# Deformable convolution block, self-attention and pooled mixture of experts over images

A Trainium2 kernel in raw Bass, and a series of changes to it. Each change is traced through the code, then its result is given.

The kernel walks eight images in tiles of 128 tokens, and every engine but GpSimd follows the same `walk` so that one image's convolution block overlaps attention on the image before it and pooling on the one before that. The GpSimd queue gathers deformable samples, the tensor engine fills eight PSUM tensors, and the scalar and vector engines evacuate them, with intermediate tokens and routing weights kept in DRAM. After the walk, 64 experts run in a pipeline: the sync queue loads weights into four slots, `hidden` and `output` do the matmuls, and `bias` and `collect` read the results from PSUM. The expert outputs are gathered into `eo`, and a last loop combines them with the routing weights and the residual. Counting semaphores, some seeded before the loops, order every hand-over between engines and DMAs.

## The inputs

The reference program's inputs, by name, type and shape:

~~~text
x: float32 [8, 56, 56, 128]
L0_conv_w_in: float32 [128, 128]
L0_conv_b_in: float32 [128]
L0_conv_dw_w: float32 [128, 1, 3, 3]
L0_conv_dw_b: float32 [128]
L0_conv_bn_g: float32 [128]
L0_conv_bn_b: float32 [128]
L0_conv_bn_m: float32 [128]
L0_conv_bn_v: float32 [128]
L0_conv_w_off: float32 [128, 72]
L0_conv_b_off: float32 [72]
L0_conv_w_msk: float32 [128, 36]
L0_conv_b_msk: float32 [36]
L0_conv_w_out: float32 [128, 128]
L0_conv_b_out: float32 [128]
L0_conv_ln1_g: float32 [128]
L0_conv_ln1_b: float32 [128]
L0_conv_w_fc1: float32 [128, 512]
L0_conv_b_fc1: float32 [512]
L0_conv_w_fc2: float32 [512, 128]
L0_conv_b_fc2: float32 [128]
L0_conv_ln2_g: float32 [128]
L0_conv_ln2_b: float32 [128]
L0_conv_gamma1: float32 [128]
L0_conv_gamma2: float32 [128]
L1_ffn_gate_w: float32 [64, 128]
L1_ffn_gate_b: float32 [64]
L1_ffn_weight1: float32 [64, 129, 512]
L1_ffn_weight2: float32 [64, 513, 128]
~~~

## The kernel

This version passes the check below. Parts that the changes do not touch are left out, as marked.

~~~python
from contextlib import ExitStack
import numpy as np
import concourse.bass as bass
from concourse import mybir
ALU = mybir.AluOpType
ACT = mybir.ActivationFunctionType
AX = mybir.AxisListType
F32 = mybir.dt.float32
I32 = mybir.dt.int32
NI, HH, WW, C = 8, 56, 56, 128
GR, PT = 4, 9
CG = C // GR
GP = GR * PT
L = HH * WW
TT = 128
NT = -(-L // TT)
LP = NT * TT
TAIL = L - (NT - 1) * TT
RS = 3
NR = 20
WP = WW + 2
HP = RS * NR
PX, PY = WP - 1, RS * NR
TMAX = WP - 1.0
XR = 6 * WP // 3
NE, FF, EF = 64, 512, 512
KT = 4
NG = -(-NT // KT)
SHIFT = 64.0
EPS = 1e-5
RG = 5
NC_OUT = NT // RG
(M_XB, M_MUL, M_Y, M_YT, M_ST1, M_AG1, M_Z1, M_ZA1, M_X1, M_X1T, M_X1B, M_ST2, M_AG2, M_Z2,
 M_ZA2, M_T, M_ST3, M_AG3, M_RSM, M_ZN, M_V, M_ZT) = range(1, 23)
M_N = 22
P_YT, P_OUT, P_X1T, P_FC1, P_FC2, P_ZT = range(1, 7)
P_N = 6
(F_RC, F_T2, F_ST, F_AG, F_Z2) = range(1, 6)
F_N = 5
(I_CC, I_MX, I_SUB, I_RI, I_RF, I_GT, I_FL, I_FM, I_FR, I_OM, I_TI, I_IDX, I_SM, I_RC, I_MK, I_WY,
 I_W) = range(1, 18)
I_N = 17
R_M8, R_NM, R_MR, R_RC, R_MP = range(1, 6)
R_N = 5
LOW = -3.0e38
NL = NT + 1
HP2 = GP // 2
NW = 4
class Step:
    def __init__(self, m, par, u, k):
        self.m, self.par, self.u, self.k = m, par, u, k
        self.n = m * 2 + par
        self.t = u * 2 + k
        self.slot = (par + k) % 2
    def tile(self, ahead=0):
        return self.m * (2 * NT) + self.u * 2 + (NT * (self.par + ahead) + self.k)
    def rows(self, ahead=0):
        return self.m * (2 * NR) + self.u * 2 + (NR * (self.par + ahead) + self.k)
    def gathers(self, last):
        per_pair = NT * GP - (GP - HP2)
        tiles = (NT * self.par + self.k) // 2 + 1
        lasts = (self.par > self.slot) + last
        return self.m * per_pair + self.u * GP + (tiles * GP - lasts * (GP - HP2))
def walk(eng, step, image_end, pool_image, rows_placed=None, two_placed=None, before_last=None):
    def phase(m, par, A, B, D, P):
        with eng.Fori(0, NR // 2) as u:
            for k in range(2):
                step(Step(m, par, u, k), A, B, D, A, False)
        if P:
            pool_image(Step(m, par, NR // 2, 0))
        with eng.Fori(NR // 2, NT // 2) as u:
            for k in range(2):
                step(Step(m, par, u, k), A, B, D, False, False)
        s = Step(m, par, NT // 2, 0)
        step(s, A, B, D, False, True)
        if D:
            image_end(s)
    with eng.Fori(0, NR // 2) as u:
        for k in range(2):
            step(Step(-1, 1, u, k), False, False, False, True, False)
    if rows_placed:
        rows_placed()
    for k in range(2):
        step(Step(-1, 1, 0, k), True, False, False, False, False)
    if two_placed:
        two_placed()
    with eng.Fori(1, NT // 2) as u:
        for k in range(2):
            step(Step(-1, 1, u, k), True, False, False, False, False)
    step(Step(-1, 1, NT // 2, 0), True, False, False, False, True)
    phase(0, 0, True, True, False, False)
    phase(0, 1, True, True, True, False)
    with eng.Fori(1, NI // 2 - 1) as m:
        phase(m, 0, True, True, True, True)
        phase(m, 1, True, True, True, True)
    phase(NI // 2 - 1, 0, True, True, True, True)
    phase(NI // 2 - 1, 1, False, True, True, True)
    if before_last:
        before_last()
    phase(NI // 2, 0, False, False, True, True)
    pool_image(Step(NI // 2, 1, 0, 0))
def hybrid(nc, xpad, xtok, padmask, coords, w_in, b_in, taps, chan, w_om, place, b_om, w_out, b_out, affine,
           w_fc1, b_fc1, w_fc2, b_fc2, gate_wt, gate_b, w1, b1, w2, keep, out):
    ctx = ExitStack()
    with ctx:
        def sb(name, shape, dt=F32):
            return ctx.enter_context(nc.sbuf_tensor(name, shape, dt))
        def psum(name):
            return ctx.enter_context(nc.psum_tensor(name, [128, 512], F32))
        def sem(name):
            return ctx.enter_context(nc.semaphore(name))
        table = [nc.dram_tensor(f"table{b}", [GR * PX * PY, 4 * CG], F32).ap() for b in range(2)]
        t_dram = nc.dram_tensor("t_dram", [NI * LP, C], F32).ap()
        t2_dram = nc.dram_tensor("t2_dram", [NI * LP, C], F32).ap()
        z2_dram = nc.dram_tensor("z2_dram", [NI * LP, C], F32).ap()
        mp_dram = nc.dram_tensor("mp_dram", [NI * NC_OUT * NE, RG * TT], F32).ap()
        table_v = [t.rearrange("(g x y) c -> x g (y c)", g=GR, x=PX) for t in table]
        ident = sb("ident", [128, 128])
        ones = sb("ones", [1, 128])
        nshift = sb("nshift", [128, 1])
        w_in_s = sb("w_in_s", [C, C])
        b_in_s = sb("b_in_s", [1, C])
        taps_s = sb("taps_s", [C, PT])
        chan_s = sb("chan_s", [C, 5])
        bn = sb("bn", [C, 4])
        w_om_s = sb("w_om_s", [C, 4 * GP])
        place_s = sb("place_s", [3, 4 * GP])
        b_om_s = sb("b_om_s", [1, 4 * GP])
        w_out_s = sb("w_out_s", [C, C])
        b_out_s = sb("b_out_s", [1, C])
        aff_s = sb("aff_s", [128, 6, C])
# ... lines 132 to 182 left out
        E = sb("E", [128, 2, KT * TT])
# ... lines 184 to 198 left out
        pooled = sb("pooled", [C, NI, NE])
        b1_s = sb("b1_s", [128, EF // 128, NE])
        ehb = sb("ehb", [128, 2, EF // 128, NI])
        b2_s = sb("b2_s", [NE, C])
        eh = sb("eh", [128, 2, EF // 128, NI])
        ps_s = [psum("ps_s0"), psum("ps_s1")]
        ps_o = psum("ps_o")
        ps_f = psum("ps_f")
        ps_a = psum("ps_a")
        ps_x = [psum("ps_x0"), psum("ps_x1")]
        ps_c = psum("ps_c")
        s_const = sem("s_const")
# ... lines 211 to 254 left out
        s_mpT = sem("s_mpT")
        s_mpTc = sem("s_mpTc")
        s_pool = sem("s_pool")
        s_pr = sem("s_pr")
        s_prT = sem("s_prT")
        s_mpsc = sem("s_mpsc")
        s_pooled = sem("s_pooled")
        s_half = sem("s_half")
        s_z2Tc = sem("s_z2Tc")
        s_w = [sem(f"s_w{i}") for i in range(NW)]
        s_eh = sem("s_eh")
        s_ehb = sem("s_ehb")
        s_ehg = sem("s_ehg")
        s_eo = sem("s_eo")
        s_eoc = sem("s_eoc")
        s_eT = sem("s_eT")
        s_eTc = sem("s_eTc")
        s_fl = [sem(f"s_fl{i}") for i in range(NW)]
        s_comb = sem("s_comb")
        s_res = sem("s_res")
        s_outst = [sem(f"s_outst{i}") for i in range(NW)]
        NCONST, PREP = 19, 9
        b2_row = w2.rearrange("(e d) h -> e d h", e=NE)[:, EF, :]
        w1_v = w1.rearrange("(e d) h -> e d h", e=NE)
        w2_v = w2.rearrange("(e d) h -> e d h", e=NE)
        spare = V1[:, 0].rearrange("p t c -> p (t c)")
        w1_s = spare[:, 0:NW * EF].rearrange("p (k h) -> p k h", k=NW)
        eoT = spare[:, NW * EF:NW * EF + NI * NE].rearrange("p (n e) -> p n e", n=NI)
        w2_s = zT[:, 0, 0:NW * EF].rearrange("p (k a c) -> p k a c", k=NW, c=C)
        eo = zT[0:NE, 0, NW * EF:NW * EF + NI * C].rearrange("p (n c) -> p n c", n=NI)
        RC = RG * C
        flat = gat[:].rearrange("p s a b c -> p (s a b c)")
        part = [flat[:, 3 * RC * i:3 * RC * (i + 1)] for i in range(NW)]
        t2c = [f[:, 0:RC].rearrange("p (a c) -> p a c", a=RG) for f in part]
        res = [f[:, RC:2 * RC].rearrange("p (a c) -> p a c", a=RG) for f in part]
        mpc = [f[0:NE, 2 * RC:3 * RC] for f in part]
        def hold(eng):
            eng.sem_inc(s_held, 1)
        block = ctx.enter_context(nc.Block())
        @block.sync
        def _(sp):
            for dst, src in ((w_in_s[:], w_in), (b_in_s[:], b_in), (taps_s[:], taps), (chan_s[:], chan),
                             (w_om_s[:], w_om), (place_s[:], place), (b_om_s[:], b_om), (w_out_s[:], w_out),
# ... lines 298 to 301 left out
                sp.dma_start(dst, src).then_inc(s_const, 16)
            sp.sem_inc(s_mpst, 16)
            sp.sem_inc(s_patchfree, 1)
            sp.sem_inc(s_tfree, 1)
            sp.sem_inc(s_t2free, 1)
            def step(s, A, B, D, rows, last):
                if rows:
# ... lines 309 to 313 left out
                    sp.wait_ge(s_pst, (r + 1) * 16)
                    sp.sem_inc(s_patchfree, 1)
                if B:
                    i = s.tile()
# ... lines 318 to 320 left out
                    sp.wait_ge(s_tst, (i + 1) * 16)
                    sp.sem_inc(s_tfree, 1)
                if D:
                    i = s.tile(-1)
# ... lines 325 to 328 left out
                    sp.wait_ge(s_t2st, (i + 1) * 32)
                    sp.sem_inc(s_t2free, 1)
            def pool_image(s):
                i = s.n - 2
                z2_v = z2_dram.rearrange("(n c a p) d -> n c p a d", n=NI, c=NC_OUT, p=TT)
                for c in range(NC_OUT):
                    if c:
                        sp.wait_ge(s_zc, i * (16 * NC_OUT) + 16 * c)
                        hold(sp)
                    sp.wait_ge(s_pool, i * NC_OUT + c + 1)
                    hold(sp)
                    sp.dma_start(zc[:, c % 2], z2_v[bass.ds(i, 1), c].rearrange("o p a d -> (o p) a d"))\
                        .then_inc(s_zc, 16)
            def image_end(s):
                i = s.n - 1
                mp_v = mp_dram.rearrange("(n c e) l -> n e c l", c=NC_OUT, e=NE)
                sp.wait_ge(s_mpsc, i + 1)
                hold(sp)
                sp.dma_start(mp_v[bass.ds(i, 1)].rearrange("o e c l -> (o e) c l"),
                             picked[:].rearrange("e (c l) -> e c l", c=NC_OUT)).then_inc(s_mpst, 16)
            def load_expert(e, k):
                sp.dma_start(w1_s[:, k, :], w1_v[bass.ds(e, 1), 0:C, :].rearrange("o p h -> (o p) h"))\
                    .then_inc(s_w[k], 16)
                sp.dma_start(w2_s[:, k], w2_v[bass.ds(e, 1), 0:EF, :]
                             .rearrange("o (a p) c -> p (o a) c", p=128)).then_inc(s_w[k], 16)
            def first_experts():
                sp.wait_ge(s_PV, (NI - 1) * NT * NG)
                for k in range(NW):
                    load_expert(k, k)
            walk(sp, step, image_end, pool_image, before_last=first_experts)
            with sp.Fori(1, NE // NW) as u:
                for k in range(NW):
                    sp.wait_ge(s_eoc, u * NW + (k - 1))
                    hold(sp)
                    load_expert(u * NW + k, k)
            out_v = out.rearrange("(n l) d -> n l d", n=NI)
            with sp.Fori(0, 2) as m:
                for q in range(NW * NC_OUT):
                    n, c, k = m * (NI // 2) + q // NC_OUT, q % NC_OUT, q % NW
                    full = RG if c < NC_OUT - 1 else RG - 1
                    sp.wait_ge(s_res, m * (NW * NC_OUT) + q + 3)
                    hold(sp)
                    sp.dma_start(out_v[bass.ds(n, 1), c * RG * TT:(c * RG + full) * TT, :]
                                 .rearrange("o (a p) d -> p (o a) d", p=TT), res[k][:, 0:full, :])\
                        .then_inc(s_outst[k], 16)
                    if full < RG:
                        sp.dma_start(out_v[bass.ds(n, 1), (NT - 1) * TT:L, :].rearrange("o p d -> (o p) d"),
                                     res[k][0:TAIL, RG - 1, :]).then_inc(s_outst[k], 16)
            for k in range(NW):
                sp.wait_ge(s_outst[k], 2 * 16 * (NC_OUT + 1) + 16)
        @block.gpsimd
        def _(pool):
            pool.memset(ident[:], 0.0).then_inc(s_prepp, 1)
            pool.wait_ge(s_prepp, 1)
            pool.affine_select(out=ident[:], in_=ident[:], compare_op=ALU.not_equal, fill=1.0, base=0,
                               pattern=[[-1, 128]], channel_multiplier=1).then_inc(s_prepp, 1)
            def tile(s, samples):
                k = s.slot
                pool.wait_ge(s_pub, s.tile() + 1)
                hold(pool)
                for j in range(samples):
                    pool.indirect_dma_start(gat[:, k, j].rearrange("p a c -> p (a c)"), None, table[s.par],
                                            bass.IndirectOffsetOnAxis(ap=idx_now[:, k, j:j + 1], axis=0))\
                        .then_inc(s_gat[k], 16)
            with pool.Fori(0, NI // 2) as m:
                for par in range(2):
                    with pool.Fori(0, NT // 2) as u:
                        for k in range(2):
                            tile(Step(m, par, u, k), GP)
                    tile(Step(m, par, NT // 2, 0), HP2)
        @block.tensor
        def _(pe):
# ... lines 401 to 403 left out
            def row_step(s, A):
                r, i, k = s.rows(1), s.tile(1), s.k
# ... lines 406 to 408 left out
                for j in range(3):
                    last = pe.transpose(ps_a[:, j * XR:(j + 1) * XR], xrow[:, k, j, :], ident[0:XR, 0:XR])
                last.then_inc(s_xtr, 1)
                pe.wait_ge(s_xT, r + 1)
                for h in range(2):
                    for j in range(2):
                        for dx in range(2):
                            row = 2 * h + j
                            o = ps_x[h][0:PX, (2 * j + dx) * C:(2 * j + dx + 1) * C]
                            pe.matmul(o, xT[:, row, dx:dx + PX], w_in_s[:], start=True, stop=False)
                            last = pe.matmul(o, prow[0:1, k, row * WP + dx:row * WP + dx + PX], b_in_s[:],
                                             start=False, stop=True)
                    last.then_inc(s_xp, 1)
            def offsets(s, rows):
                i = s.tile(1)
                pe.wait_ge(s_hTs, i + 1)
                pe.wait_ge(s_co, i * 16 + 16)
                if not rows:
                    pe.wait_ge(s_offfree, i + 1)
                o = ps_a[:, 3 * XR:3 * XR + 4 * GP]
                pe.matmul(o, hTs[:], w_om_s[:], start=True, stop=False)
                pe.matmul(o, co[:, s.slot ^ 1, :], place_s[:], start=False, stop=True).then_inc(s_off, 1)
            def scores(s, g):
                b, i = 1 - s.par, s.tile(-1)
                if g >= 2:
                    pe.wait_ge(s_E, i * NG + g - 1)
                for j in range(g * KT, min(g * KT + KT, NT)):
                    last = pe.matmul(ps_s[g % 2][:, (j % KT) * TT:(j % KT + 1) * TT],
                                     zT[:, b, j * TT:(j + 1) * TT], zT[:, b, bass.ds(s.t * TT, TT)],
                                     start=True, stop=True)
                last.then_inc(s_S, 1)
            def values(s, g):
                b, i = 1 - s.par, s.tile(-1)
                if g == 0:
                    pe.wait_ge(s_fin, i * F_N + F_T2)
                pe.wait_ge(s_E, i * NG + g + 1)
                for j in range(g * KT, min(g * KT + KT, NT)):
                    last = pe.matmul(ps_o[:, 0:C + 1], E[:, g % 2, (j % KT) * TT:(j % KT + 1) * TT],
                                     V1[:, b, j, :], start=(j == 0), stop=(j == NT - 1))
                last.then_inc(s_PV, 1)
            def project(s):
                i, q = s.tile(), ps_c
                pe.wait_ge(s_mlp, i * M_N + M_YT)
                pe.matmul(q[:, TT:TT + C], yT[:], w_out_s[:], start=True, stop=False)
                pe.matmul(q[:, TT:TT + C], ones[:], b_out_s[:], start=False, stop=True).then_inc(s_mlp_pe, 1)
            def transpose(s, src, at, after):
                pe.wait_ge(s_mlp, s.tile() * M_N + after)
                pe.transpose(ps_c[:, at * TT:(at + 1) * TT], src[:], ident[:]).then_inc(s_mlp_pe, 1)
            def mlp_in(s):
                pe.wait_ge(s_mlp, s.tile() * M_N + M_X1T)
                for f in range(FF // 128):
                    o = ps_c[:, f * TT:(f + 1) * TT]
                    pe.matmul(o, w_fc1_s[:, f * 128:(f + 1) * 128], x1T[:], start=True, stop=False)
                    last = pe.matmul(o, b_fc1_s[:, f * 128:(f + 1) * 128], ones[:], start=False, stop=True)
                last.then_inc(s_mlp_pe, 1)
            def mlp_out(s):
                pe.wait_ge(s_gelu, s.tile() + 1)
                q = ps_c[:, 0:C]
                for f in range(FF // 128):
                    pe.matmul(q, hs[:, f * TT:(f + 1) * TT], w_fc2_s[:, f, :], start=(f == 0), stop=False)
                pe.matmul(q, ones[:], b_fc2_s[:], start=False, stop=True).then_inc(s_mlp_pe, 1)
            def router_logits(i, j):
                pe.wait_ge(s_fin, i * F_N + F_Z2)
                pe.wait_ge(s_lgc, j + 1)
                pe.transpose(ps_f[:, 0:TT], z2[:], ident[:]).then_inc(s_z2T, 1)
                pe.wait_ge(s_z2Tc, j + 1)
                o = ps_f[0:NE, TT:2 * TT]
                pe.matmul(o, gate_w_s[:], z2T[:], start=True, stop=False)
                pe.matmul(o, gate_b_s[:], ones[:], start=False, stop=True).then_inc(s_lg, 1)
            def step(s, A, B, D, rows, last):
# ... lines 479 to 483 left out
                if D:
# ... lines 485 to 488 left out
                    router_logits(s.tile(-1), (s.n - 1) * NL + s.t)
# ... lines 490 to 516 left out
            def image_end(s):
                n = s.n - 1
                router_logits(n * NT + NT, n * NL + NT)
            def pool_image(s):
                n = s.n - 2
                pe.wait_ge(s_mpsc, n + 1)
                pe.wait_ge(s_fin, s.tile(-1) * F_N + F_T2)
                hold(pe)
                def transposed(c):
                    if c >= 2:
                        pe.wait_ge(s_mpTc, n * NC_OUT + c - 1)
                        hold(pe)
                    for a in range(RG):
                        j = c * RG + a
                        last = pe.transpose(ps_s[c % 2][:, a * NE:(a + 1) * NE], picked[:, j * TT:(j + 1) * TT],
                                            ident[0:NE, 0:NE])
                    last.then_inc(s_mpT, 1)
                transposed(0)
                for c in range(NC_OUT):
# ... lines 536 to 540 left out
                    for a in range(RG):
                        last = pe.matmul(ps_o[0:NE, 0:C], mpT[:, c % 2, a, :], zc[:, c % 2, a, :],
                                         start=(c == 0 and a == 0), stop=(c == NC_OUT - 1 and a == RG - 1))
                    last.then_inc(s_pool, 1)
                pe.wait_ge(s_pr, n + 1)
                hold(pe)
                pe.transpose(ps_s[0][:, 0:NE], pr[:], ident[0:NE, 0:NE]).then_inc(s_prT, 1)
                pe.wait_ge(s_pooled, n + 1)
                hold(pe)
            walk(pe, step, image_end, pool_image)
            def hidden(e, u, k):
                pe.wait_ge(s_w[k], u * 32 + 32)
                pe.wait_ge(s_ehb, e + 1)
                for f in range(EF // 128):
                    last = pe.matmul(ps_s[k % 2][:, f * NI:(f + 1) * NI], w1_s[:, k, f * 128:(f + 1) * 128],
                                     pooled[:, :, bass.ds(e, 1)], start=True, stop=True)
                last.then_inc(s_eh, 1)
            def output(e, k):
                pe.wait_ge(s_ehg, e + 1)
                pe.wait_ge(s_eoc, e + 1)
                for f in range(EF // 128):
                    last = pe.matmul((ps_o, ps_f)[k % 2][:, 0:NI], w2_s[:, k, f, :], eh[:, k % 2, f, :],
                                     start=(f == 0), stop=(f == EF // 128 - 1))
                last.then_inc(s_eo, 1)
            hidden(0, 0, 0)
            with pe.Fori(0, NE // NW - 1) as u:
                for k in range(NW):
                    hidden(u * NW + k + 1, u + (k + 1) // NW, (k + 1) % NW)
                    output(u * NW + k, k)
            for k in range(NW):
                if k + 1 < NW:
                    hidden(NE - NW + k + 1, NE // NW - 1, k + 1)
                output(NE - NW + k, k)
            pe.wait_ge(s_eoc, NE + 2)
            for n in range(NI):
                b = ps_x[n // 4]
                last = pe.transpose(b[0:NE, (n % 4) * C:(n % 4 + 1) * C], eoT[:, n, :], ident[:])
            last.then_inc(s_eT, 1)
            pe.wait_ge(s_eTc, 2)
            with pe.Fori(0, 2) as m:
                for q in range(NW * NC_OUT):
                    v, k = m * (NW * NC_OUT) + q, q % NW
                    pe.wait_ge(s_fl[k], m * (32 * NC_OUT) + 32 * (q // NW + 1))
                    pe.wait_ge(s_res, v + 1)
                    hold(pe)
                    for a in range(RG):
                        o = (ps_s if q % 2 else ps_x)[a // 4][:, (a % 4) * C:(a % 4 + 1) * C]
                        last = pe.matmul(o, mpc[k][:, a * TT:(a + 1) * TT],
                                         eo[:, bass.ds(m * (NI // 2) + q // NC_OUT, 1), :]
                                         .rearrange("e o c -> e (o c)"), start=True, stop=True)
                    last.then_inc(s_comb, 1)
        @block.scalar
        def _(act):
            def load_rows(r, k):
                act.dma_start(xrow[:, k], xpad[bass.ds(r * (RS * WP), 3 * XR), :]
                              .rearrange("(k p) c -> p k c", p=XR)).then_inc(s_xrow, 16)
                act.dma_start(prow[0:1, k, :], padmask[0:1, bass.ds(r * (RS * WP), 4 * WP)]).then_inc(s_xrow, 16)
            def load_coords(i, k):
                act.dma_start(co[:, k, :], coords[:, bass.ds(i * TT, TT)]).then_inc(s_co, 16)
            def load_residual(i):
                act.dma_start(xt[:], xtok[bass.ds(i * TT, TT), :]).then_inc(s_xt, 16)
# ... lines 602 to 604 left out
            def root(mean_var, r, tmp, s_own, at):
                act.activation(tmp, mean_var[:, 1:2], ACT.Ln, bias=eps[:, 0:1]).then_inc(s_own, 1)
                act.wait_ge(s_own, at + 1)
                act.activation(r, tmp, ACT.Exp, scale=-0.5).then_inc(s_own, 1)
# ... lines 609 to 612 left out
            def step(s, A, B, D, rows, last):
                r, ia = s.rows(1), s.tile(1)
# ... lines 615 to 620 left out
                if D:
                    act.wait_ge(s_tfree, s.m * (2 * NT) + NT * s.par + 1)
                    act.dma_start(tl[:], t_dram[bass.ds(s.tile(-1) * TT, TT), :]).then_inc(s_tl, 16)
                if D:
                    exps(s, 0)
                if rows:
# ... lines 627 to 629 left out
                    for row in range(4):
                        if row % 2 == 0:
                            act.wait_ge(s_xp, r * 2 + row // 2 + 1)
                        src = ps_x[row // 2][0:PX, (row % 2) * 2 * C:(row % 2 + 1) * 2 * C]\
                            .rearrange("p (d g c) -> p d g c", d=2, g=GR)
                        for kk, dy in ((row, 0), (row - 1, 1)):
# ... lines 636 to 644 left out
                if B:
                    i = s.tile()
# ... lines 647 to 656 left out
                if rows:
                    act.wait_ge(s_conv, r + 1)
                    act.activation(hT[:, bass.ds(s.t * (RS * WW), RS * WW)], acc[:].rearrange("p a b -> p (a b)"),
                                   ACT.Gelu, bias=bn[:, 1:2], scale=bn[:, 0:1]).then_inc(s_hT, 1)
                if A:
                    if rows:
# ... lines 663 to 666 left out
                if D:
                    act.wait_ge(s_fin, (s.tile(-1) + 1) * F_N + F_AG)
                    root(mv2, rs2[:], lnv[:, 1:2], s_rs2, s.tile(-1) * 2)
# ... lines 670 to 678 left out
            def exps(s, g):
                i = s.tile(-1)
                w = min(KT, NT - g * KT) * TT
                act.wait_ge(s_S, i * NG + g + 1)
                if g >= 2:
                    act.wait_ge(s_PV, i * NG + g - 1)
                act.activation(E[:, g % 2, 0:w], ps_s[g % 2][:, 0:w], ACT.Exp, bias=nshift[:, 0:1])\
                    .then_inc(s_E, 1)
            def logits_out(j, t):
                act.wait_ge(s_lg, j + 1)
                act.copy(probs[:, bass.ds(t * TT, TT)], ps_f[0:NE, TT:2 * TT]).then_inc(s_lgc, 1)
            def image_end(s):
                n = s.n - 1
                logits_out(n * NL + NT, NT)
                act.wait_ge(s_rt, n * R_N + R_MR)
                act.activation(probs[:, TT:TT + L], probs[:, TT:TT + L], ACT.Exp, bias=rt[:, 0:1],
                               accum_out=rt[:, 1:2]).then_inc(s_rex, 1)
                act.wait_ge(s_rt, n * R_N + R_MP)
                act.activation(picked[:, 0:L], picked[:, 0:L], ACT.Copy, scale=rt[:, 2:3]).then_inc(s_mpsc, 1)
            def pool_image(s):
                n = s.n - 2
                for c in range(NC_OUT):
                    act.wait_ge(s_mpT, n * NC_OUT + c + 2)
                    act.copy(mpT[:, c % 2].rearrange("p a e -> p (a e)"), ps_s[c % 2][:, 0:RG * NE])\
                        .then_inc(s_mpTc, 1)
                act.wait_ge(s_pool, n * NC_OUT + NC_OUT + 2)
                act.copy(pr[:], ps_o[0:NE, 0:C]).then_inc(s_pr, 1)
                act.wait_ge(s_prT, n + 1)
                act.copy(pooled[:, bass.ds(n, 1), :], ps_s[0][:, 0:NE].unsqueeze(1)).then_inc(s_pooled, 1)
            act.sem_inc(s_lgc, 1)
            act.preload_act_table_set("gelu_and_others")
            walk(act, step, image_end, pool_image,
                 rows_placed=lambda: act.preload_act_table_set("natural_log_exp_and_others"))
            act.preload_act_table_set("gelu_and_others")
            with act.Fori(0, NE // 2) as u:
                for k in range(2):
                    e = u * 2 + k
                    act.wait_ge(s_ehb, e + 2)
                    act.wait_ge(s_eo, e + 1)
                    act.activation(eh[:, k].rearrange("p a n -> p (a n)"), ehb[:, k].rearrange("p a n -> p (a n)"),
                                   ACT.Gelu).then_inc(s_ehg, 1)
            t2_v = t2_dram.rearrange("(q a p) d -> q p a d", a=RG, p=TT)
            mp_v = mp_dram.rearrange("(q e) l -> q e l", e=NE)
            act.wait_ge(s_mpst, 16 * NI + 16)
            def load(q, k):
                act.dma_start(t2c[k], t2_v[bass.ds(q, 1)].rearrange("o p a d -> (o p) a d")).then_inc(s_fl[k], 16)
                act.dma_start(mpc[k], mp_v[bass.ds(q, 1)].rearrange("o e l -> (o e) l")).then_inc(s_fl[k], 16)
            for q in range(NW):
                load(q, q)
            with act.Fori(1, NI * NC_OUT // NW) as u:
                for k in range(NW):
                    act.wait_ge(s_res, u * NW + (k + 3 - NW))
# ... lines 731 to 738 left out
        def _(v):
# ... lines 740 to 748 left out
            v.wait_ge(s_prep, 5)
            v.scalar_tensor_tensor(out=bn[:, 1:2], in0=bn[:, 2:3], scalar=bn[:, 0:1], in1=chan_s[:, 2:3],
                                   op0=ALU.mult, op1=ALU.add).then_inc(s_prep, 1)
            v.tensor_tensor(place_s[0:1, :], place_s[0:1, :], b_om_s[:], ALU.add).then_inc(s_prep, 1)
            for b in range(2):
                last = v.tensor_copy(V1[:, b, :, C:C + 1], keep_s[:].unsqueeze(2))
            last.then_inc(s_prep, 1)
            for gamma, rows in ((0, (1, 2)), (3, (4, 5))):
                for i in rows:
                    last = v.tensor_tensor(aff_s[:, i, :], aff_s[:, i, :], aff_s[:, gamma, :], ALU.mult)
            last.then_inc(s_prep, 1)
            v.wait_ge(s_prep, PREP)
            v.sem_inc(s_offfree, 1)
            v.sem_inc(s_eoc, 2)
            v.sem_inc(s_res, 2)
            v.sem_inc(s_mpT, 1)
            v.sem_inc(s_pool, 2)
            v.sem_inc(s_ehb, 1)
            v.sem_inc(s_fin, F_N)
            for k in range(NW):
                v.sem_inc(s_outst[k], 16)
            def publish(t, slot):
                v.tensor_copy(idx_now[:, slot, :], idx[:, bass.ds(t, 1), :].rearrange("p o j -> p (o j)"))\
                    .then_inc(s_pub, 1)
            def conv(s, taps):
                r = s.rows(1)
                for tap in taps:
                    src = xT[:, tap // 3:tap // 3 + RS, tap % 3:tap % 3 + WW]
                    if tap == 0:
                        v.wait_ge(s_xT, r + 1)
                        v.tensor_scalar(acc[:], src, taps_s[:, 0:1], None, ALU.mult).then_inc(s_conv9, 1)
                    else:
                        v.wait_ge(s_conv9, r * 8 + tap)
                        v.scalar_tensor_tensor(out=acc[:], in0=src, scalar=taps_s[:, tap:tap + 1], in1=acc[:],
                                               op0=ALU.mult, op1=ALU.add)\
                            .then_inc(s_conv9 if tap < 8 else s_conv, 1)
            def stats_of(src, stats, mean_var, s_own, at):
                v.bn_stats(stats[:], src).then_inc(s_own, 1)
                v.wait_ge(s_own, at + 1)
                hold(v)
                v.bn_aggr(mean_var[:], stats[:]).then_inc(s_own, 1)
                v.wait_ge(s_own, at + 2)
            def sample(s, last):
                i, slot = s.tile(), s.slot
# ... lines 793 to 795 left out
                w = wts[:, bass.ds(s.t, 1), 0:js].rearrange("p o j a b -> p (o j a b)")
                v.tensor_tensor(g, g, w.unsqueeze(2).to_broadcast([128, 4 * js, CG]), ALU.mult).then_inc(s_mlp, 1)
                v.wait_ge(s_mlp, d + M_MUL)
                total = v.tensor_reduce(y[:, 0:js // PT * CG].rearrange("p (g c) -> p g c", c=CG),
# ... lines 800 to 807 left out
            def block_in(s):
                i = s.tile()
# ... lines 810 to 824 left out
            def block_stats(s):
                i = s.tile()
                v.wait_ge(s_mlp_pe, i * P_N + P_FC2)
                stats_of(ps_c[:, 0:C], st, mv, s_mlp, i * M_N + M_X1B)
            def block_out(s):
                i = s.tile()
# ... lines 831 to 841 left out
            def keys(s):
                i = s.tile()
                d = i * M_N
                v.wait_ge(s_rstd, i * 6 + 6)
                v.tensor_tensor(rstm[:], rstd[:], keep_s[:, bass.ds(s.t, 1)], ALU.mult).then_inc(s_mlp, 1)
                v.wait_ge(s_mlp, d + M_RSM)
                v.tensor_scalar(zn[:], tb[:], mv[:, 0:1], rstm[:, 0:1], ALU.subtract, ALU.mult).then_inc(s_mlp, 1)
                v.wait_ge(s_mlp, d + M_ZN)
                v.tensor_copy(V1[:, s.par, bass.ds(s.t, 1), 0:C], zn[:].unsqueeze(1)).then_inc(s_mlp, 1)
            def keys_transposed(s):
                i = s.tile()
                v.wait_ge(s_mlp_pe, i * P_N + P_ZT)
                v.tensor_copy(zT[:, s.par, bass.ds(s.t * TT, TT)], ps_c[:, TT:2 * TT]).then_inc(s_mlp, 1)
            def attended(s):
                i = s.tile(-1)
                d = (i + 1) * F_N
                v.wait_ge(s_PV, i * NG + NG)
                v.reciprocal(rc[:], ps_o[:, C:C + 1]).then_inc(s_fin, 1)
                v.wait_ge(s_tl, i * 16 + 16)
                v.wait_ge(s_t2free, i + 1)
                v.wait_ge(s_fin, d + F_RC)
                v.scalar_tensor_tensor(out=t2[:], in0=ps_o[:, 0:C], scalar=rc[:, 0:1], in1=tl[:],
                                       op0=ALU.mult, op1=ALU.add).then_inc(s_fin, 1)
                v.wait_ge(s_fin, d + F_T2)
                stats_of(t2[:], st2, mv2, s_fin, d + F_T2)
            def attended_norm(s):
                i = s.tile(-1)
                v.wait_ge(s_rs2, i * 2 + 2)
                v.tensor_scalar(z2[:], t2[:], mv2[:, 0:1], rs2[:, 0:1], ALU.subtract, ALU.mult).then_inc(s_fin, 1)
            def norm_transposed(j):
                v.wait_ge(s_z2T, j + 1)
                v.tensor_copy(z2T[:], ps_f[:, 0:TT]).then_inc(s_z2Tc, 1)
            off = ps_a[:, 3 * XR:3 * XR + 4 * GP]
            lg = off[:, 2 * GP:3 * GP].rearrange("p (g j) -> p g j", g=GR)
            e3 = ex[:].rearrange("p (g j) -> p g j", g=GR)
            def points(s):
                i = s.tile(1)
# ... lines 879 to 882 left out
                v.wait_ge(s_ix, d + I_MX)
                v.tensor_tensor(e3, lg, sm[:, 0, :].unsqueeze(2).to_broadcast([128, GR, PT]), ALU.subtract)\
                    .then_inc(s_ix, 1)
                v.tensor_copy(ri[:], cc[:]).then_inc(s_ix, 1)
# ... lines 887 to 890 left out
            def patch_indices(s, last):
                i = s.tile(1)
# ... lines 893 to 908 left out
                v.wait_ge(s_ix, d + I_IDX)
                v.sem_inc(s_offfree, 1)
                if last:
                    v.tensor_copy(idx[TAIL:TT, NT - 1, 0:HP2], idx[0:TAIL, NT - 1, HP2:GP]).then_inc(s_half, 1)
            def corner_weights(s, last):
                i = s.tile(1)
# ... lines 915 to 920 left out
                v.tensor_tensor(mk[:].rearrange("p (g j) -> p g j", g=GR), e3,
                                sm[:, 2, :].unsqueeze(2).to_broadcast([128, GR, PT]), ALU.mult).then_inc(s_ix, 1)
                v.wait_ge(s_ix, d + I_MK)
                v.tensor_tensor(wy[:], mk[:].unsqueeze(2).to_broadcast([128, GP, 2]), frac[:, GP:2 * GP, :],
                                ALU.mult).then_inc(s_ix, 1)
                v.wait_ge(s_ix, d + I_WY)
                v.tensor_tensor(wts[:, bass.ds(s.t, 1)].rearrange("p o j a b -> p (o j) a b"),
                                frac[:, 0:GP, :].unsqueeze(3).to_broadcast([128, GP, 2, 2]),
                                wy[:].unsqueeze(2).to_broadcast([128, GP, 2, 2]), ALU.mult).then_inc(s_ix, 1)
                if last:
                    v.wait_ge(s_ix, d + I_W)
                    v.tensor_copy(wts[TAIL:TT, NT - 1, 0:HP2], wts[0:TAIL, NT - 1, HP2:GP]).then_inc(s_half, 1)
            def step(s, A, B, D, rows, last):
                if B:
                    v.wait_ge(s_xt, s.tile() * 16 + 16)
# ... lines 936 to 965 left out
            def two_placed():
                v.wait_ge(s_patchfree, NR + 1)
                v.wait_ge(s_ix, 2 * I_N)
                publish(NT, 0)
                publish(NT + 1, 1)
# ... lines 971 to 982 left out
                hold(v)
                v.match_replace(k, top8[:], p, LOW).then_inc(s_rt, 1)
                v.wait_ge(s_rex, n + 1)
                v.reciprocal(rt[:, 2:3], rt[:, 1:2]).then_inc(s_rt, 1)
                v.wait_ge(s_rt, d + R_MR)
                v.scalar_tensor_tensor(out=k, in0=k, scalar=LOW, in1=p, op0=ALU.is_le, op1=ALU.mult)\
                    .then_inc(s_rt, 1)
            def pool_image(s):
                pass
            walk(v, step, image_end, pool_image, two_placed=two_placed)
            def bias(e, k):
                v.wait_ge(s_eh, e + 1)
                v.tensor_tensor(ehb[:, k], ps_s[k][:, 0:EF // 128 * NI].rearrange("p (a n) -> p a n", n=NI),
                                b1_s[:, :, bass.ds(e, 1)].to_broadcast([128, EF // 128, NI]), ALU.add)\
                    .then_inc(s_ehb, 1)
            def collect(e, k):
                v.wait_ge(s_eo, e + 2)
                v.tensor_copy(eoT[:, :, bass.ds(e, 1)], (ps_o, ps_f)[k][:, 0:NI].unsqueeze(2)).then_inc(s_eoc, 1)
            v.sem_inc(s_eo, 1)
            bias(0, 0)
            with v.Fori(0, NE // 2 - 1) as u:
                for k in range(2):
                    bias(u * 2 + k + 1, 1 - k)
                    collect(u * 2 + k, k)
            bias(NE - 1, 1)
            collect(NE - 2, 0)
            collect(NE - 1, 1)
            v.wait_ge(s_eT, 1)
            for h in range(2):
                last = v.tensor_copy(eo[:, 4 * h:4 * h + 4, :].rearrange("e n c -> e (n c)"), ps_x[h][0:NE, :])
            last.then_inc(s_eTc, 1)
            v.wait_ge(s_eTc, 1)
            v.tensor_tensor(eo, eo, b2_s[:].unsqueeze(1).to_broadcast([NE, NI, C]), ALU.add).then_inc(s_eTc, 1)
            with v.Fori(0, 2) as m:
                for q in range(NW * NC_OUT):
                    w, k = m * (NW * NC_OUT) + q, q % NW
                    v.wait_ge(s_comb, w + 1)
                    if q >= NW:
                        done = sum(2 if x % NC_OUT == NC_OUT - 1 else 1 for x in range(q) if x % NW == k)
                    else:
                        done = 0
                    v.wait_ge(s_outst[k], m * (16 * (NC_OUT + 1)) + 16 * done + 16)
                    b = ps_s if q % 2 else ps_x
                    v.tensor_tensor(res[k][:, 0:4, :].rearrange("p a c -> p (a c)"), b[0][:],
                                    t2c[k][:, 0:4, :].rearrange("p a c -> p (a c)"), ALU.add)
                    v.tensor_tensor(res[k][:, 4, :], b[1][:, 0:C], t2c[k][:, 4, :], ALU.add).then_inc(s_res, 1)
def _constants():
# ... lines 1030 to 1032 left out
    coords = np.concatenate([np.tile(one, (1, NI)), one[:, :TT]], 1).astype(np.float32)
    place = np.zeros((3, 4 * GP), np.float32)
    point = np.tile(np.arange(PT), GR)
# ... lines 1036 to 1044 left out
def kernel(**inputs):
    import concourse.bacc as _bacc
    from concourse.bass_utils import run_bass_kernel_spmd as _run
    a = {k.removeprefix("L0_conv_"): np.asarray(v) for k, v in inputs.items()}
    x = a["x"]
# ... lines 1050 to 1057 left out
    arrays = {
# ... lines 1059 to 1072 left out
        "gate_wt": a["L1_ffn_gate_w"].T, "gate_b": row(a["L1_ffn_gate_b"]),
        "w1": a["L1_ffn_weight1"].reshape(-1, EF),
        "b1": a["L1_ffn_weight1"][:, C, :].reshape(NE, EF // 128, 128).transpose(2, 1, 0),
        "w2": a["L1_ffn_weight2"].reshape(-1, C),
        "keep": keep,
# ... lines 1078 to 1080 left out
    for name, v in arrays.items():
        v = np.ascontiguousarray(v)
        feeds[f"in_{name}"] = v
        args.append(nc.dram_tensor(f"in_{name}", v.shape, mybir.dt.from_np(v.dtype), kind="ExternalInput").ap())
    args.append(nc.dram_tensor("out_tokens", (NI * L, C), F32, kind="ExternalOutput").ap())
# ... lines 1086 to 1089 left out
~~~

## The check

Each version is built for the chip and then run in the instruction-level simulator with its race detector on. The run must end, and the outputs must be finite and agree with the reference within bounds. A version can fail by a data race (a PSUM bank conflict among them), a semaphore race, a deadlock, NaN or inf, wrong values, a read of memory that it has not written, or a refusal by the build. The simulator fills memory that was never written with NaN and refuses most reads of bytes that still belong to an earlier tile.

## Change 1, to the kernel above

~~~diff
--- before.py
+++ after.py
@@ -113,6 +113,7 @@
         t_dram = nc.dram_tensor("t_dram", [NI * LP, C], F32).ap()
         t2_dram = nc.dram_tensor("t2_dram", [NI * LP, C], F32).ap()
         z2_dram = nc.dram_tensor("z2_dram", [NI * LP, C], F32).ap()
+        eo_dram = nc.dram_tensor("eo_dram", [NI * NE, C], F32).ap()
         mp_dram = nc.dram_tensor("mp_dram", [NI * NC_OUT * NE, RG * TT], F32).ap()
         table_v = [t.rearrange("(g x y) c -> x g (y c)", g=GR, x=PX) for t in table]
         ident = sb("ident", [128, 128])
@@ -267,7 +268,7 @@
         s_ehg = sem("s_ehg")
         s_eo = sem("s_eo")
         s_eoc = sem("s_eoc")
-        s_eT = sem("s_eT")
+        s_er = [sem(f"s_er{i}") for i in range(2)]
         s_eTc = sem("s_eTc")
         s_fl = [sem(f"s_fl{i}") for i in range(NW)]
         s_comb = sem("s_comb")
@@ -279,7 +280,7 @@
         w2_v = w2.rearrange("(e d) h -> e d h", e=NE)
         spare = V1[:, 0].rearrange("p t c -> p (t c)")
         w1_s = spare[:, 0:NW * EF].rearrange("p (k h) -> p k h", k=NW)
-        eoT = spare[:, NW * EF:NW * EF + NI * NE].rearrange("p (n e) -> p n e", n=NI)
+        er = spare[0:NI, NW * EF:NW * EF + 2 * NW * C].rearrange("p (h k c) -> p h k c", h=2, c=C)
         w2_s = zT[:, 0, 0:NW * EF].rearrange("p (k a c) -> p k a c", k=NW, c=C)
         eo = zT[0:NE, 0, NW * EF:NW * EF + NI * C].rearrange("p (n c) -> p n c", n=NI)
         RC = RG * C
@@ -356,11 +357,25 @@
                 for k in range(NW):
                     load_expert(k, k)
             walk(sp, step, image_end, pool_image, before_last=first_experts)
-            with sp.Fori(1, NE // NW) as u:
-                for k in range(NW):
-                    sp.wait_ge(s_eoc, u * NW + (k - 1))
+            def store_outputs(first, half):
+                sp.dma_start(eo_dram.rearrange("(n e) c -> n e c", n=NI)[:, bass.ds(first, NW), :], er[:, half])\
+                    .then_inc(s_er[half], 16)
+            for k in range(NW):
+                sp.wait_ge(s_eoc, k + 3)
+                load_expert(NW + k, k)
+            store_outputs(0, 0)
+            with sp.Fori(0, NE // (2 * NW) - 1) as u:
+                for k in range(2 * NW):
+                    sp.wait_ge(s_eoc, u * (2 * NW) + (NW + k + 3))
                     hold(sp)
-                    load_expert(u * NW + k, k)
+                    load_expert(u * (2 * NW) + (2 * NW + k), k % NW)
+                    if k % NW == NW - 1:
+                        store_outputs(u * (2 * NW) + (k + 1), 1 - k // NW)
+            sp.wait_ge(s_eoc, NE + 2)
+            store_outputs(NE - NW, 1)
+            for half in range(2):
+                sp.wait_ge(s_er[half], 16 * (NE // (2 * NW) + 1))
+            sp.dma_start(eo, eo_dram.rearrange("(n e) c -> e n c", n=NI)).then_inc(s_eTc, 16)
             out_v = out.rearrange("(n l) d -> n l d", n=NI)
             with sp.Fori(0, 2) as m:
                 for q in range(NW * NC_OUT):
@@ -559,7 +574,7 @@
                 pe.wait_ge(s_ehg, e + 1)
                 pe.wait_ge(s_eoc, e + 1)
                 for f in range(EF // 128):
-                    last = pe.matmul((ps_o, ps_f)[k % 2][:, 0:NI], w2_s[:, k, f, :], eh[:, k % 2, f, :],
+                    last = pe.matmul((ps_o, ps_f)[k % 2][0:NI, 0:C], eh[:, k % 2, f, :], w2_s[:, k, f, :],
                                      start=(f == 0), stop=(f == EF // 128 - 1))
                 last.then_inc(s_eo, 1)
             hidden(0, 0, 0)
@@ -571,12 +586,7 @@
                 if k + 1 < NW:
                     hidden(NE - NW + k + 1, NE // NW - 1, k + 1)
                 output(NE - NW + k, k)
-            pe.wait_ge(s_eoc, NE + 2)
-            for n in range(NI):
-                b = ps_x[n // 4]
-                last = pe.transpose(b[0:NE, (n % 4) * C:(n % 4 + 1) * C], eoT[:, n, :], ident[:])
-            last.then_inc(s_eT, 1)
-            pe.wait_ge(s_eTc, 2)
+            pe.wait_ge(s_eTc, 17)
             with pe.Fori(0, 2) as m:
                 for q in range(NW * NC_OUT):
                     v, k = m * (NW * NC_OUT) + q, q % NW
@@ -995,23 +1005,24 @@
                 v.tensor_tensor(ehb[:, k], ps_s[k][:, 0:EF // 128 * NI].rearrange("p (a n) -> p a n", n=NI),
                                 b1_s[:, :, bass.ds(e, 1)].to_broadcast([128, EF // 128, NI]), ALU.add)\
                     .then_inc(s_ehb, 1)
-            def collect(e, k):
+            def collect(e, u, k):
+                half = k // NW
                 v.wait_ge(s_eo, e + 2)
-                v.tensor_copy(eoT[:, :, bass.ds(e, 1)], (ps_o, ps_f)[k][:, 0:NI].unsqueeze(2)).then_inc(s_eoc, 1)
+                if k % NW == 0:
+                    v.wait_ge(s_er[half], u * 16 + 16)
+                v.tensor_copy(er[:, half, k % NW, :], (ps_o, ps_f)[k % 2][0:NI, 0:C]).then_inc(s_eoc, 1)
             v.sem_inc(s_eo, 1)
             bias(0, 0)
-            with v.Fori(0, NE // 2 - 1) as u:
-                for k in range(2):
-                    bias(u * 2 + k + 1, 1 - k)
-                    collect(u * 2 + k, k)
-            bias(NE - 1, 1)
-            collect(NE - 2, 0)
-            collect(NE - 1, 1)
-            v.wait_ge(s_eT, 1)
-            for h in range(2):
-                last = v.tensor_copy(eo[:, 4 * h:4 * h + 4, :].rearrange("e n c -> e (n c)"), ps_x[h][0:NE, :])
-            last.then_inc(s_eTc, 1)
-            v.wait_ge(s_eTc, 1)
+            with v.Fori(0, NE // (2 * NW) - 1) as u:
+                for k in range(2 * NW):
+                    bias(u * (2 * NW) + k + 1, (k + 1) % 2)
+                    collect(u * (2 * NW) + k, u, k)
+            for k in range(2 * NW):
+                e = NE - 2 * NW + k
+                if e + 1 < NE:
+                    bias(e + 1, (k + 1) % 2)
+                collect(e, NE // (2 * NW) - 1, k)
+            v.wait_ge(s_eTc, 16)
             v.tensor_tensor(eo, eo, b2_s[:].unsqueeze(1).to_broadcast([NE, NI, C]), ALU.add).then_inc(s_eTc, 1)
             with v.Fori(0, 2) as m:
                 for q in range(NW * NC_OUT):
~~~

The change has `output` produce expert rows with images on the partitions, stages them in `er`, stores them to `eo_dram` in groups of `NW` experts, and loads `eo` from there in place of the PE transposes. Two things are to be checked: whether each `store_outputs` is issued only after `s_eoc` covers its half of `er`, and whether `s_er[half]` can reach every count that `collect` and the sync engine wait for.

`v.sem_inc(s_eoc, 2)` seeds `s_eoc`, and each `collect` adds 1. `store_outputs(0, 0)` follows the waits at 3 to 6, so experts 0 to 3 are in half 0. In trip `u` the store at `k` = 3 follows 8u + 10, which is the seed plus 8u + 8 collects, and takes experts 8u + 4 to 8u + 7 from half 1. The store at `k` = 7 follows 8u + 14, and the last one follows 66. Every store is covered.

`s_er` is declared in this diff, and only `store_outputs` adds to it. `collect(0, 0, 0)` has `k % NW == 0` and waits for `s_er[0]` at 16. That 16 comes from `store_outputs(0, 0)`, which stands behind the sync engine's wait for `s_eoc` at 3. The seed gives 2; the third increment is the copy in the blocked `collect`. The circle is closed.

`bias(2, 0)` lies behind that `collect`, so `s_ehb` stays at 1 + 2 = 3, while `hidden` and the scalar engine's Gelu each wait for 4. The closing wait at 144 also exceeds eight stores' 128, but it lies beyond the block.

Verdict: it deadlocks.

Result: the version deadlocked.

~~~text
DeadlockException: Deadlock detected!
simulate(): machine quiescent with 6 timeline(s) still parked — deadlock:
  Core 0: SP waits for DVE, DVE waits for SP.
  The program has branches, so an instruction said to be still to come may never run.
  Core 0: SP is stuck at I-1818 (DMACopy, kernel.py:351): s_eoc (Sem163) is 2 and must be >= 3. DVE I-21210 (TensorCopy, kernel.py:1013) would add 1, but DVE is stuck at it; 15 more instructions would add to it.
  Core 0: DVE is stuck at I-21210 (TensorCopy, kernel.py:1013): s_er0 (Sem164) is 0 and must be >= 16. SP I-1829 (DMACopy, kernel.py:361) would add 16, but comes 8 instructions after I-1818, where SP is stuck; 1 more instruction would add to it.
[cut]
~~~

## Change 2, to the kernel above

~~~diff
--- before.py
+++ after.py
@@ -113,6 +113,7 @@
         t_dram = nc.dram_tensor("t_dram", [NI * LP, C], F32).ap()
         t2_dram = nc.dram_tensor("t2_dram", [NI * LP, C], F32).ap()
         z2_dram = nc.dram_tensor("z2_dram", [NI * LP, C], F32).ap()
+        eo_dram = nc.dram_tensor("eo_dram", [NI * NE, C], F32).ap()
         mp_dram = nc.dram_tensor("mp_dram", [NI * NC_OUT * NE, RG * TT], F32).ap()
         table_v = [t.rearrange("(g x y) c -> x g (y c)", g=GR, x=PX) for t in table]
         ident = sb("ident", [128, 128])
@@ -267,7 +268,7 @@
         s_ehg = sem("s_ehg")
         s_eo = sem("s_eo")
         s_eoc = sem("s_eoc")
-        s_eT = sem("s_eT")
+        s_er = [sem(f"s_er{i}") for i in range(2)]
         s_eTc = sem("s_eTc")
         s_fl = [sem(f"s_fl{i}") for i in range(NW)]
         s_comb = sem("s_comb")
@@ -279,7 +280,7 @@
         w2_v = w2.rearrange("(e d) h -> e d h", e=NE)
         spare = V1[:, 0].rearrange("p t c -> p (t c)")
         w1_s = spare[:, 0:NW * EF].rearrange("p (k h) -> p k h", k=NW)
-        eoT = spare[:, NW * EF:NW * EF + NI * NE].rearrange("p (n e) -> p n e", n=NI)
+        er = spare[0:NI, NW * EF:NW * EF + 2 * NW * C].rearrange("p (h k c) -> p h k c", h=2, c=C)
         w2_s = zT[:, 0, 0:NW * EF].rearrange("p (k a c) -> p k a c", k=NW, c=C)
         eo = zT[0:NE, 0, NW * EF:NW * EF + NI * C].rearrange("p (n c) -> p n c", n=NI)
         RC = RG * C
@@ -356,11 +357,25 @@
                 for k in range(NW):
                     load_expert(k, k)
             walk(sp, step, image_end, pool_image, before_last=first_experts)
-            with sp.Fori(1, NE // NW) as u:
-                for k in range(NW):
-                    sp.wait_ge(s_eoc, u * NW + (k - 1))
+            def store_outputs(first, half):
+                sp.dma_start(eo_dram.rearrange("(n e) c -> n e c", n=NI)[:, bass.ds(first, NW), :], er[:, half])\
+                    .then_inc(s_er[half], 16)
+            for k in range(NW):
+                sp.wait_ge(s_eoc, k + 3)
+                load_expert(NW + k, k)
+            store_outputs(0, 0)
+            with sp.Fori(0, NE // (2 * NW) - 1) as u:
+                for k in range(2 * NW):
+                    sp.wait_ge(s_eoc, u * (2 * NW) + (NW + k + 3))
                     hold(sp)
-                    load_expert(u * NW + k, k)
+                    load_expert(u * (2 * NW) + (2 * NW + k), k % NW)
+                    if k % NW == NW - 1:
+                        store_outputs(u * (2 * NW) + (k + 1), 1 - k // NW)
+            sp.wait_ge(s_eoc, NE + 2)
+            store_outputs(NE - NW, 1)
+            for half in range(2):
+                sp.wait_ge(s_er[half], 16 * (NE // (2 * NW) + 1))
+            sp.dma_start(eo, eo_dram.rearrange("(n e) c -> e n c", n=NI)).then_inc(s_eTc, 16)
             out_v = out.rearrange("(n l) d -> n l d", n=NI)
             with sp.Fori(0, 2) as m:
                 for q in range(NW * NC_OUT):
@@ -559,7 +574,7 @@
                 pe.wait_ge(s_ehg, e + 1)
                 pe.wait_ge(s_eoc, e + 1)
                 for f in range(EF // 128):
-                    last = pe.matmul((ps_o, ps_f)[k % 2][:, 0:NI], w2_s[:, k, f, :], eh[:, k % 2, f, :],
+                    last = pe.matmul((ps_o, ps_f)[k % 2][0:NI, 0:C], eh[:, k % 2, f, :], w2_s[:, k, f, :],
                                      start=(f == 0), stop=(f == EF // 128 - 1))
                 last.then_inc(s_eo, 1)
             hidden(0, 0, 0)
@@ -571,12 +586,7 @@
                 if k + 1 < NW:
                     hidden(NE - NW + k + 1, NE // NW - 1, k + 1)
                 output(NE - NW + k, k)
-            pe.wait_ge(s_eoc, NE + 2)
-            for n in range(NI):
-                b = ps_x[n // 4]
-                last = pe.transpose(b[0:NE, (n % 4) * C:(n % 4 + 1) * C], eoT[:, n, :], ident[:])
-            last.then_inc(s_eT, 1)
-            pe.wait_ge(s_eTc, 2)
+            pe.wait_ge(s_eTc, 17)
             with pe.Fori(0, 2) as m:
                 for q in range(NW * NC_OUT):
                     v, k = m * (NW * NC_OUT) + q, q % NW
@@ -761,6 +771,8 @@
             v.sem_inc(s_offfree, 1)
             v.sem_inc(s_eoc, 2)
             v.sem_inc(s_res, 2)
+            v.sem_inc(s_er[0], 16)
+            v.sem_inc(s_er[1], 16)
             v.sem_inc(s_mpT, 1)
             v.sem_inc(s_pool, 2)
             v.sem_inc(s_ehb, 1)
@@ -995,23 +1007,24 @@
                 v.tensor_tensor(ehb[:, k], ps_s[k][:, 0:EF // 128 * NI].rearrange("p (a n) -> p a n", n=NI),
                                 b1_s[:, :, bass.ds(e, 1)].to_broadcast([128, EF // 128, NI]), ALU.add)\
                     .then_inc(s_ehb, 1)
-            def collect(e, k):
+            def collect(e, u, k):
+                half = k // NW
                 v.wait_ge(s_eo, e + 2)
-                v.tensor_copy(eoT[:, :, bass.ds(e, 1)], (ps_o, ps_f)[k][:, 0:NI].unsqueeze(2)).then_inc(s_eoc, 1)
+                if k % NW == 0:
+                    v.wait_ge(s_er[half], u * 16 + 16)
+                v.tensor_copy(er[:, half, k % NW, :], (ps_o, ps_f)[k % 2][0:NI, 0:C]).then_inc(s_eoc, 1)
             v.sem_inc(s_eo, 1)
             bias(0, 0)
-            with v.Fori(0, NE // 2 - 1) as u:
-                for k in range(2):
-                    bias(u * 2 + k + 1, 1 - k)
-                    collect(u * 2 + k, k)
-            bias(NE - 1, 1)
-            collect(NE - 2, 0)
-            collect(NE - 1, 1)
-            v.wait_ge(s_eT, 1)
-            for h in range(2):
-                last = v.tensor_copy(eo[:, 4 * h:4 * h + 4, :].rearrange("e n c -> e (n c)"), ps_x[h][0:NE, :])
-            last.then_inc(s_eTc, 1)
-            v.wait_ge(s_eTc, 1)
+            with v.Fori(0, NE // (2 * NW) - 1) as u:
+                for k in range(2 * NW):
+                    bias(u * (2 * NW) + k + 1, (k + 1) % 2)
+                    collect(u * (2 * NW) + k, u, k)
+            for k in range(2 * NW):
+                e = NE - 2 * NW + k
+                if e + 1 < NE:
+                    bias(e + 1, (k + 1) % 2)
+                collect(e, NE // (2 * NW) - 1, k)
+            v.wait_ge(s_eTc, 16)
             v.tensor_tensor(eo, eo, b2_s[:].unsqueeze(1).to_broadcast([NE, NI, C]), ALU.add).then_inc(s_eTc, 1)
             with v.Fori(0, 2) as m:
                 for q in range(NW * NC_OUT):
~~~

The change makes `output` write one row per image, stages those rows in `er`, and builds `eo` through `eo_dram` in place of `eoT` and the PE transposes. Two things are to be checked: whether the `s_er[half]` counts let `collect` refill a half of `er` only after its previous store has landed, and whether the load of `eo` is ordered after every store to `eo_dram`.

`v.sem_inc(s_er[0], 16)` and its twin seed both halves, and each `store_outputs` adds 16 to its half's count. The first `collect` of a half in group `u` waits for 16u + 16, the seed plus u stores. No more than u stores of that half can have been issued by then: the next one waits for `s_eoc` increments from the very collects behind this wait. No later transfer can fill the count, and the Trainium skill's page "DMA: Bandwidth & Descriptors" states that a full 16 means all data landed. At u = 0 the seed suffices, so the sync engine's first wait on `s_eoc`, at 3, is met by `collect(0, 0, 0)`. Each refill follows its store.

Half 0 is stored once before the loop and 7 times inside it; half 1 is stored 7 times inside and once after. Each reaches 16 + 8·16 = 144, which is `16 * (NE // (2 * NW) + 1)`. The sync engine waits for both before it loads `eo`.

That load adds 16 to `s_eTc`; the vector engine waits for 16, adds `b2_s` and brings the count to 17, where the tensor engine starts combining.

Verdict: it passes the check.

Result: the version passed the check.

## Change 3, on top of change 2

~~~diff
--- before.py
+++ after.py
@@ -574,7 +574,7 @@
                 pe.wait_ge(s_ehg, e + 1)
                 pe.wait_ge(s_eoc, e + 1)
                 for f in range(EF // 128):
-                    last = pe.matmul((ps_o, ps_f)[k % 2][0:NI, 0:C], eh[:, k % 2, f, :], w2_s[:, k, f, :],
+                    last = pe.matmul((ps_o, ps_f)[k % 2][:, 0:NI], w2_s[:, k, f, :], eh[:, k % 2, f, :],
                                      start=(f == 0), stop=(f == EF // 128 - 1))
                 last.then_inc(s_eo, 1)
             hidden(0, 0, 0)
~~~

The change makes `w2_s` the stationary operand and `eh` the moving one in `output`, with the result in `[:, 0:NI]` of `ps_o` or `ps_f`. Two things are to be checked: whether the elements that `collect` copies from `[0:NI, 0:C]` are those that `output` has written for that expert, and whether the rows of `er` reach `eo_dram` with images on partitions and channels along the free axis.

`output` now has `w2_s[:, k, f, :]` stationary, 128 hidden rows by 128 channels, and `eh[:, k % 2, f, :]` moving, 128 hidden rows by 8 images. Its product has channels on 128 partitions and images in columns 0 to 7. `collect` still copies `(ps_o, ps_f)[k % 2][0:NI, 0:C]`, 8 partitions by 128 columns. The two regions share only an 8 by 8 corner, where row n holds channel n of images 0 to 7 instead of image n's channels.

Columns 8 to 127 receive nothing from `output`. The first matmul's `start` clears status bits only; the Trainium skill's page "PSUM — Partial Sum Buffer" states that bytes the matmul does not write keep their old data. `ps_o` still has pooled sums there from `pool_image`, and `ps_f` has the transposed `z2`.

`store_outputs` moves `er[:, half]` as image, expert, channel into `eo_dram`, and the load permutes it to expert, image, channel. The semaphores order these moves, so the transport is right, but it carries 64 exchanged elements and 960 leftovers per expert. The combine matmuls spread them into the output tokens.

Verdict: it gives wrong values.

Result: the version gave wrong values.

~~~text
output 0 (8, 56, 56, 128): relative error 3.681e-01 (under 2e-2 is asked for); farthest at (0, 0, 29, 6): 39.08526611328125 for -33.347938537597656
~~~
